# A change to a kernel

A Trainium2 kernel in raw Bass. Each change is traced through the code before it is run; then its result is given, and at the end why.

## The inputs

From the reference program:

~~~python
kernel_name = 'mk_xattn_ffn_d2_seqx_r4_3a98b7'
~~~

The reference program's inputs, by name, type and shape:

~~~text
x: float32 [4, 512, 512]
ctx_2048: float32 [4, 512, 512]
mask_BxS2_bk0: bool [4, 512]
L0_ffn_gate_w: float32 [1408, 512]
L0_ffn_up_w: float32 [1408, 512]
L0_ffn_down_w: float32 [512, 1408]
L0_ffn_gate_s: float32 [1408]
L0_ffn_up_s: float32 [1408]
L0_ffn_down_s: float32 [512]
L1_ffn_w_gate: float32 [2048, 512]
L1_ffn_w_up: float32 [2048, 512]
L1_ffn_w_down: float32 [512, 2048]
~~~

## The kernel

This version passes the check below. Parts that the changes do not touch are left out, as marked.

~~~python
import concourse.bass as bass
from concourse import mybir
from contextlib import ExitStack
T, D, B, S2 = 2048, 512, 4, 512
I0, I1 = 1408, 2048
P = 128
NT = T // P
TPB = NT // B
KD = D // P
C0, C1 = I0 // P, I1 // P
PAIRS = NT // 2
FP8_MAX, ACT_FLOOR, W_FLOOR = 448.0, 1e-4, 1e-6
Q_EPS, LN_EPS = 1e-5, 1e-5
HALF_OFFSET = 1536.0
ROUND_HALF = 2.0 ** 23 + 0x6600
ROUND_WHOLE = 2.0 ** 23 + 0x6600
# ... lines 17 to 22 left out
def fused_blocks(nc, x, ctx_t, ctx_n, mask, gate_t, up_t, down_t, gate_s, up_s, down_s,
                 wg_t, wu_t, wd_t, had512, had128, eye, half, out):
    fp32, bf16, fp16 = mybir.dt.float32, mybir.dt.bfloat16, mybir.dt.float16
# ... lines 26 to 28 left out
    AX = mybir.AxisListType
    RMAX, RADD = bass.bass_isa.ReduceOp.max, bass.bass_isa.ReduceOp.add
    with ExitStack() as ctx:
        def sb(name, shape, dt=fp32):
            return ctx.enter_context(nc.sbuf_tensor(name, shape, dt))
        def sem(name):
            return ctx.enter_context(nc.semaphore(name))
        X = sb("X", [P, NT, D])
        H512 = sb("H512", [P, KD, D], fp16)
# ... lines 38 to 47 stand in the diff
        ds_bc = sb("ds_bc", [P, D])
        one_bf = sb("one_bf", [1, P], bf16)
        ones = sb("ones", [16, P])
        one_f = ones[0:1, :]
        mbias = sb("mbias", [1, B * S2], bf16)
        vrow = sb("vrow", [1, B])
        valid = sb("valid", [P, B])
# ... lines 55 to 60 left out
        cmx = sb("cmx", [P, B, 16])
        cmx_top = sb("cmx_top", [16, B])
        cmx_diag = sb("cmx_diag", [16, B, 16])
        cinv = sb("cinv", [P, B, 16])
        csd = sb("csd", [P, B, 16])
        KB = 256
        arena = sb("arena", [P, 161 * KB])
        def cut(kb, words, dt=fp32):
            a = arena[:, int(kb * KB):int(kb * KB) + words]
            return a if dt == fp32 else a.bitcast(dt)
# ... lines 71 to 75 left out
        ctxT = cut(96, 4096).rearrange("p (e k m) -> p e k m", e=2, k=KD)
        wdq = cut(112, 4096).rearrange("p (e k m) -> p e k m", e=2, k=KD)
        a_xn = [cut(128 + 2 * u, 512) for u in range(2)]
        a_v = [cut(132 + 2 * u, 512) for u in range(2)]
        a_pow = cut(136, 512)
# ... lines 81 to 86 stand in the diff
        hh = cut(34, 2816, fp16).rearrange("p (c m) -> p c m", c=C0)
# ... lines 88 to 94 stand in the diff
        b_mark = [cut(16 + 4 * u, 1024, bf16) for u in range(2)]
        w1raw = [cut(24, 2048), cut(84, 2048)]
        Wg = cut(34, 4096, bf16).rearrange("p (k i) -> p k i", k=KD)
# ... lines 98 to 100 left out
        ctxs = cut(96, 16384).rearrange("p (e t k m) -> p e t k m", e=B, t=2, k=KD)
# ... lines 102 to 125 left out
        a_sm = sb("a_sm", [P, 2, 3, KD])
# ... lines 127 to 129 left out
        ps = ctx.enter_context(nc.psum_tensor("ps", [P, 8, 512], fp32))
        def bank(i):
            return ps[:, i, :]
        def bank4(i):
            return ps[:, i, :].rearrange("p (k m) -> p k m", k=4)
# ... lines 135 to 144 left out
        prep, ones_r, mask_r, wdq_r, eye16 = (
            sem(n) for n in ("prep", "ones_ready", "mask_ready", "wdq_ready", "eye16"))
        ds_ps, ds_r, valid_ps, valid_r = sem("ds_ps"), sem("ds_ready"), sem("valid_ps"), sem("valid_ready")
        c_amax0, c_amax, c_turned, c_top, c_all, c_small, c_scaled, c_grid = (
            sem("c_" + n) for n in ("amax0", "amax", "max_turned", "max_top", "all", "small", "scaled", "grid"))
        st_step, st_rstd = {}, {}
        for g in "abcd":
            st_step[g], st_rstd[g] = sem(g + "_stat"), sem(g + "_rstd")
        a_xn_r, a_smalls, a_v_r, a_round, a_xdq_r, a_tp, a_xT_r, a_mm, a_add = (
            sem("a_" + n) for n in ("xn_ready", "smalls", "v_ready", "rounding", "xdq_ready", "transposed", "xT_ready", "product", "added"))
        b_xn_r, b_tp, b_xh_r, b_xl_r, b_gu, b_sil_r, b_h_r, b_hh_r, b_hl_r, b_dn, b_scaled, b_add = (
            sem("b_" + n) for n in ("xn_ready", "transposed", "xh_ready", "xl_ready", "gate_up", "silu", "hidden", "hid_hi", "hid_lo", "down", "scaled", "added"))
        ctx2_in = sem("ctx2_in")
        c_xn_r, c_tp, c_xT_r, c_sc, c_neg, c_p_r, c_ptp, c_pT_r, c_ro, c_norm, c_add = (
            sem("c_" + n) for n in ("xn_ready", "transposed", "xT_ready", "scores", "neg_max", "probs", "probs_transposed", "pT_ready", "readout", "norm", "added"))
        d_xn_r, d_tp, d_xh_r, d_xl_r, d_f, d_fsm, d_fr, d_qtp, d_qT_r, d_gu, d_sil_r, d_h_r = (
            sem("d_" + n) for n in ("xn_ready", "transposed", "xh_ready", "xl_ready", "fwht", "front_smalls", "front_rounded", "q_transposed", "qT_ready", "gate_up", "silu", "hidden"))
        d_bf0, d_bfp, d_bfl = sem("d_butterfly_first"), sem("d_butterfly_pool"), sem("d_butterfly_last_tile")
        d_hl_r = sem("d_hT_low")
# ... lines 164 to 169 stand in the diff
        def tile_of(t, j):
            return t[:, bass.ds(j, 1), :].rearrange("p a d -> p (a d)")
        def wait(eng, s, v):
            if not isinstance(v, int) or v > 0:
                eng.wait_ge(s, v)
        def tiles(eng, body, lead, lag, start=None, stop=None):
# ... lines 176 to 181 left out
                    body(2 * pair + u, u)
            for k in range(end, NT + lag if stop is None else stop):
# ... lines 184 to 189 stand in the diff
            return t[:, e, :].unsqueeze(2).to_broadcast([P, 16, P])
        def at(k, n):
# ... lines 192 to 213 left out
            return w1_src[2][:, 4 * (n - 8):4 * (n - 8) + 4, :]
        @block.sync
# ... lines 216 to 222 stand in the diff
            sp.dma_start(X[:, 0, :], x_v[:, 0, :]).then_inc(x0_in[0], 16)
            for dst, src in ((mhalf[:, :], half), (I32[:, :], eye)):
                sp.dma_start(dst, src).then_inc(const_in, 16)
            sp.dma_start(X[:, 1, :], x_v[:, 1, :]).then_inc(x0_in[1], 16)
            sp.dma_start(ctxT[:, 0, 3, :], ctx_t[0][3 * P:4 * P, :]).then_inc(cT0_in[3], 16)
            sp.dma_start(X[:, 2:4, :], x_v[:, 2:4, :]).then_inc(x_in[0], 16)
# ... lines 229 to 233 left out
            sp.dma_start(H512[:, :, :], had512.rearrange("(k p) m -> p k m", p=P)).then_inc(had_in, 16)
            x_load(2)
            x_load(3)
            def w1a_load(k):
                if k >= 2:
                    sp.wait_ge(w1a_done, 3 * (k - 1))
# ... lines 240 to 251 stand in the diff
            for e in range(B):
                if e:
                    sp.wait_ge(ctx2_in, 32 * e)
                for t, src in enumerate((ctx_t, ctx_n)):
                    sp.dma_start(ctxs[:, B - 1 - e, t, :, :], src[e].rearrange("(k p) m -> p k m", p=P)).then_inc(ctx2_in, 16)
            sp.wait_ge(w1a_done, 3 * NT)
            sp.wait_ge(b_add, NT)
# ... lines 259 to 328 left out
        def _(act):
# ... lines 330 to 337 left out
            def context_back(e, b):
                act.wait_ge(c_round, rounds_by(e, b))
                for n in range(4):
                    last = nc.scalar.activation(wdq[:, e % 2, b, n * P:n * P + P], wdq[:, e % 2, b, n * P:n * P + P], ACT.Copy,
                                                scale=csd[:, e, 4 * b + n:4 * b + n + 1])
                last.then_inc(wdq_r, 1)
            def a_scale(j):
                u = j % 2
                act.wait_ge(a_smalls, 3 * j + 3)
                wait(act, a_round, 4 * j - 4)
                for b in range(KD):
                    nc.scalar.activation(a_v[u][:, b * P:b * P + P], a_xn[u][:, b * P:b * P + P], ACT.Copy,
                                         scale=a_sm[:, u, 2, b:b + 1]).then_inc(a_v_r, 1)
            def a_back(j):
                u = j % 2
                act.wait_ge(a_round, 4 * j + 4)
                wait(act, a_tp, j - 1)
                for b in range(KD):
                    nc.scalar.activation(a_xdq[u][:, b * P:b * P + P], a_q[u][:, b * P:b * P + P], ACT.Copy,
                                         scale=a_sm[:, u, 1, b:b + 1]).then_inc(a_xdq_r, 1)
            def a_evac(j):
# ... lines 359 to 367 stand in the diff
                                         accum_out=wabs[:, i, k:k + 1]).then_inc(w1a_done, 1)
            def b_evac(j):
                at = j % 4 * P
                act.wait_ge(b_tp, j + 1)
                wait(act, b_gu, C0 * (j // 2 - 1))
                nc.scalar.activation(xhT[:, :, at:at + P], bank4(2 + j % 2), ACT.Copy).then_inc(b_xh_r, 1)
            def b_silu(g, c):
                n = C0 * g + c
                act.wait_ge(b_gu, n + 1)
                wait(act, b_h_r, n - 1)
                nc.scalar.activation(b_sil[n % 2], bank(n % 2)[:, 0:2 * P], ACT.Silu, scale=gs[:, c:c + 1]).then_inc(b_sil_r, 1)
            def b_high(g, c):
                n, at = C0 * g + c, g % 2 * 2 * P
                act.wait_ge(b_h_r, n + 1)
                if c == 0:
# ... lines 383 to 434 stand in the diff
            a_scale(0)
            context_scaled(0, 1)
            context_scaled(0, 2)
            context_scaled(0, 3)
            a_scale(1)
            context_back(0, 0)
# ... lines 441 to 588 left out
        def _(dve):
# ... lines 590 to 600 left out
            def norm(g, j, u, dst, ready):
                r = room[g]
                dve.wait_ge(st_rstd[g], j + 1)
                V.tensor_scalar(dst, tile_of(X, j), mv[r][:, u, 0:1], rstd[r][:, u, :], ALU.subtract, ALU.mult).then_inc(ready, 1)
            def first_context_max(b):
                dve.wait_ge(cT0_in[b], 16)
                V.tensor_reduce(cmx[:, 0, 4 * b:4 * b + 4], ctxT[:, 0, b, :].rearrange("p (n m) -> p n m", m=P), AX.X, ALU.max,
                                apply_absolute_value=True).then_inc(c_amax0, 1)
            def context_max(e):
                dve.wait_ge(cT_in[e], 16)
# ... lines 611 to 622 stand in the diff
                w, grid = wdq[:, e % 2, b, :], ctxT[:, e % 2, b, :]
                dve.wait_ge(c_scaled, 4 * e + b + 1)
                V.tensor_scalar(grid.bitcast(i32), w.bitcast(i32), EXPONENT, None, ALU.bitwise_and).then_inc(c_grid, 1)
                dve.wait_ge(c_grid, 8 * e + 2 * b + 1)
                V.tensor_scalar(grid, grid, E4M3_LEAST, ROUND_E4M3, ALU.max, ALU.mult).then_inc(c_grid, 1)
            def context_rounding(e, b):
                w, grid = wdq[:, e % 2, b, :], ctxT[:, e % 2, b, :]
                dve.wait_ge(c_grid, 8 * e + 2 * b + 2)
                V.tensor_tensor(w, w, grid, ALU.add).then_inc(c_round, 1)
                dve.wait_ge(c_round, rounds_by(e, b) - 1)
                V.tensor_tensor(w, w, grid, ALU.subtract).then_inc(c_round, 1)
            def a_stats(j):
                if j < 2:
                    dve.wait_ge(x0_in[j], 16)
                else:
                    dve.wait_ge(x_in[j // 4], 16)
                stats("a", j, j % 2)
            def a_norm(j):
                u = j % 2
# ... lines 642 to 648 stand in the diff
                                apply_absolute_value=True).then_inc(a_smalls, 1)
                dve.wait_ge(a_smalls, n + 1)
                V.tensor_scalar(back, a, ACT_FLOOR, 1.0 / FP8_MAX, ALU.max, ALU.mult).then_inc(a_smalls, 1)
                dve.wait_ge(a_smalls, n + 2)
                V.reciprocal(to8, back).then_inc(a_smalls, 1)
            def a_grids(j):
                u, n = j % 2, 4 * j
                dve.wait_ge(a_v_r, 4 * j + 4)
                wait(dve, a_round, n)
                V.tensor_scalar(a_pow.bitcast(i32), a_v[u].bitcast(i32), EXPONENT, None, ALU.bitwise_and).then_inc(a_round, 1)
                dve.wait_ge(a_round, n + 1)
                V.tensor_scalar(a_grid, a_pow, E4M3_LEAST, ROUND_E4M3, ALU.max, ALU.mult).then_inc(a_round, 1)
            def a_rounding(j):
                u, n = j % 2, 4 * j
# ... lines 663 to 683 stand in the diff
            for b in range(KD):
                first_context_max(b)
            a_stats(1)
            context_top(0)
            a_norm(0)
            context_scales(0)
# ... lines 690 to 703 left out
            V.tensor_copy(I16[:, :], I32[:, :]).then_inc(eye16, 1)
            a_stats(2)
            a_residual(0)
            b_stats(0)
            a_norm(2)
# ... lines 709 to 717 stand in the diff
                V.tensor_scalar(mbias[:, :], mrow[:, :], 1.0, -MASKED, ALU.subtract, ALU.mult).then_inc(mask_r, 1)
            def weight_scales():
                dve.wait_ge(w1a_done, 3 * NT)
                V.tensor_reduce(wsum[:, :], wabs[:, :, :], AX.X, ALU.add).then_inc(prep, 1)
                dve.wait_ge(prep, 2)
                V.tensor_scalar(wscale[:, :], wtot[:, :], 1.0 / (D * I1), Q_EPS, ALU.mult, ALU.max).then_inc(prep, 1)
# ... lines 724 to 726 left out
            def b_hidden(g, c):
                n = C0 * g + c
                dve.wait_ge(b_sil_r, n + 1)
                wait(dve, b_hl_r, n - 1)
                V.scalar_tensor_tensor(b_h[n % 2], bank(n % 2)[:, 2 * P:4 * P], us[:, c:c + 1], b_sil[n % 2],
                                       ALU.mult, ALU.mult).then_inc(b_h_r, 1)
            def h_low(g, c):
                n, at = C0 * g + c, g % 2 * 2 * P
                dve.wait_ge(b_hh_r, n + 1)
                if c == 0:
                    wait(dve, b_dn, 2 * g - 2)
                V.tensor_tensor(hl[:, c, at:at + 2 * P], b_h[n % 2], hh[:, c, at:at + 2 * P], ALU.subtract).then_inc(b_hl_r, 1)
            def round_weights(n, u, i):
# ... lines 740 to 743 left out
                V.scalar_tensor_tensor(W1[:, bass.ds(n, 1), :].rearrange("p a w -> p (a w)"), w1raw[u], thr[:, bass.ds(i, 1)],
                                       b_mark[u], ALU.is_gt, ALU.subtract).then_inc(w1_done, 1)
            def b_down(j):
                t = j % 4
                dve.wait_ge(b_dn, j + 1)
                wait(dve, b_add, j - 1)
                V.tensor_tensor(b_tmp[t % 2], bank(6 + t % 2), ds_bc[:, :], ALU.mult).then_inc(b_scaled, 1)
# ... lines 751 to 832 stand in the diff
            def c_body(k, u):
                w = 1 - u
# ... lines 835 to 1025 left out
        def _(pe):
            M = nc.tensor.matmul
            def transposes(dst, src, eye_sb, done):
                for b in range(KD):
                    last = nc.tensor.transpose(dst[:, b, :], src[:, b * P:b * P + P], eye_sb)
                last.then_inc(done, 1)
            def a_turn(j):
# ... lines 1033 to 1062 stand in the diff
            def gate_up_b(g, c):
                n, at = C0 * g + c, g % 2 * 2 * P
                wait(pe, b_h_r, n - 1)
                for i, W in enumerate((gW, uW)):
                    order = [(part, b) for b in range(KD) for part in (xhT, xlT)]
                    if n == 0:
                        order = [(part, b) for part in (xhT, xlT) for b in range(KD)]
                    for part, b in order:
                        if n == 0 and i == 0 and b == 0:
                            pe.wait_ge(b_xh_r if part is xhT else b_xl_r, 2)
                        last = M(bank(n % 2)[:, 2 * P * i:2 * P * i + 2 * P], W[:, b, c * P:c * P + P], part[:, b, at:at + 2 * P],
                                 start=(b == 0 and part is xhT), stop=(b == KD - 1 and part is xlT))
                last.then_inc(b_gu, 1)
# ... lines 1076 to 1081 stand in the diff
                    for part in (hh, hl):
                        last = M(bank(6 + j % 2), part[:, c, at:at + P], dW[:, c, :],
# ... lines 1084 to 1123 stand in the diff
                w = 1 - u
                if on(k + 1):
                    pe.wait_ge(c_xn_r, k + 2)
                    wait(pe, c_xT_r, k)
                    transposes(bank4(w), c_xn[w], I32[:, :], c_tp)
# ... lines 1129 to 1177 left out
            def q_turn(j):
                pe.wait_ge(d_fr, j + 1)
                for b in range(KD):
                    last = nc.tensor.transpose(qT_bank[:, b, :], drh[:, b, :, 0], I16[:, :])
                last.then_inc(d_qtp, 1)
            def gate_up(k, u, n):
# ... lines 1184 to 1186 left out
                for i, W in enumerate((Wg, Wu)):
                    for b in range(KD):
                        last = M(bank(2 * (n % 2) + i), d_qT[u][:, b, :], W[:, b, D * n:D * n + D],
                                 start=(b == 0), stop=(b == KD - 1))
                last.then_inc(d_gu, 1)
            pe.wait_ge(const_in, 32)
            max_turn(0)
            pe.wait_ge(ones_r, 2)
            max_spread(0)
# ... lines 1196 to 1204 stand in the diff
            b_turn(1)
            pe.wait_ge(gu_in, 32)
            for g in range(PAIRS):
                b_group(g)
            pe.wait_ge(b_scaled, NT)
            pe.wait_ge(valid_r, 1)
# ... lines 1211 to 1345 left out
~~~

## The check

Each version is built for the chip and then run in the instruction-level simulator with its race detector on. The run must end, and the outputs must be finite and agree with the reference within bounds. A version can fail by a data race, a semaphore race, a deadlock, NaN or inf, wrong values, a read of memory that it has not written, or a refusal by the build. The simulator fills memory that was never written with NaN and refuses most reads of bytes that still belong to an earlier tile. The race detector takes semaphore waits and drains, with what follows from them, as order. Queue order serves between TensorE's matmuls and transposes, except in the row-tile case below; on another engine it does not order a compute instruction's write after an earlier compute instruction's read, whatever the distance. It also counts as data races, when nothing orders them, two engines on one PSUM bank and 32-partition quadrant, reads included; two matmuls from different row tiles of one tiling mode into one bank and quadrant; and two Pool instructions in which different Q7 cores both read or both write the same 16 partitions, the cores being counted from each operand's start partition. A wait on an engine's compute instruction covers its earlier compute instructions. Most reads of SBUF or PSUM bytes last written under another tensor's name are refused, padding included.

## Change 1, to the kernel above

~~~diff
--- before.py
+++ after.py
@@ -38,10 +38,11 @@
         I32 = sb("I32", [P, P])
         I16 = sb("I16", [P, P], fp16)
         mhalf = sb("mhalf", [P, 1])
-        bn, mv, carrier, ve, rstd = {}, {}, {}, {}, {}
+        bn, mv, carrier, ve, rstd, shift = {}, {}, {}, {}, {}, {}
         for r in ("a", "b"):
             bn[r], mv[r], carrier[r] = sb("bn_" + r, [P, 2, 6]), sb("mv_" + r, [P, 2, 2]), sb("carrier_" + r, [P, 2])
             ve[r], rstd[r] = sb("ve_" + r, [P, 2, 1]), sb("rstd_" + r, [P, 2, 1])
+            shift[r] = sb("shift_" + r, [P, 2, 1])
         room = {"a": "a", "b": "b", "c": "a", "d": "b"}
         gs = sb("gs", [P, C0])
         us = sb("us", [P, C0])
@@ -81,6 +82,8 @@
         a_grid = cut(138, 512)
         a_t = cut(140, 512)
         a_q = [cut(142 + 2 * u, 512) for u in range(2)]
+        a_qh = [cut(142 + 2 * u, 256, fp16) for u in range(2)]
+        a_xqT = [cut(150 + 2 * u, 256, fp16).rearrange("p (k m) -> p k m", k=KD) for u in range(2)]
         a_xdq = [cut(146 + 2 * u, 512) for u in range(2)]
         a_xT = [cut(150 + 2 * u, 512).rearrange("p (k m) -> p k m", k=KD) for u in range(2)]
         w1a = [cut(84 + 6 * u, 1536).rearrange("p (w m) -> p w m", w=3) for u in range(2)]
@@ -88,7 +91,8 @@
         hl = cut(45, 2816, fp16).rearrange("p (c m) -> p c m", c=C0)
         xhT = cut(56, 1024, fp16).rearrange("p (k m) -> p k m", k=KD)
         xlT = cut(60, 1024, fp16).rearrange("p (k m) -> p k m", k=KD)
-        b_xn = [cut(64 + 2 * t, 512) for t in range(4)]
+        b_xn = [cut(64 + 2 * u, 512) for u in range(2)]
+        b_xh, b_xl = ([cut(kb + u, 256, fp16) for u in range(2)] for kb in (68, 70))
         b_sil = [cut(72 + 2 * u, 256) for u in range(2)]
         b_h = [cut(76 + 2 * u, 256) for u in range(2)]
         b_tmp = [cut(80 + 2 * u, 512) for u in range(2)]
@@ -164,6 +168,10 @@
         d_htp, d_hT_r, d_y, d_Y_r, d_ysm, d_yr, d_yqtp, d_yqT_r, d_dn, d_add = (
             sem("d_" + n) for n in ("h_transposed", "hT_ready", "y_product", "odd_chunks_ready", "y_smalls", "y_rounded", "yq_transposed", "yqT_ready", "down", "added"))
         d_yq_r, d_yT = sem("d_yq_ready"), [sem("d_yT_first_half"), sem("d_yT_second_half")]
+        a_shift, b_shift = sem("a_shift"), sem("b_shift")
+        a_qT, b_hT = ([sem(f"{n}_turned{u}") for u in range(2)] for n in ("a_queue", "b_queue"))
+        a_part = sem("a_part_added")
+        c_hi_r, c_lo_r = sem("c_high"), sem("c_low")
         out_done = sem("out_done")
         x_v = x.rearrange("(t p) d -> p t d", p=P)
         out_v = out.rearrange("(t p) d -> p t d", p=P)
@@ -184,6 +192,8 @@
                 body(k, k % 2)
         def rounds_by(e, b):
             return 8 * e + 2 * b + 2
+        def context_part(e, b, low):
+            return ctxT[:, e % 2, b, :].bitcast(fp16)[:, D * low:D * low + D]
         def blocks(t, e):
             return t[:, e, :, :].rearrange("p k (n m) -> p (k n) m", m=P)
         def spread(t, e):
@@ -216,7 +226,7 @@
         def _(sp):
             def ctx_load(e):
                 if e >= 2:
-                    sp.wait_ge(wdq_r, KD * (e - 1))
+                    sp.wait_ge(a_mm, TPB * (e - 1))
                 sp.dma_start(ctxT[:, e % 2, :, :], ctx_t[e].rearrange("(k p) m -> p k m", p=P)).then_inc(cT_in[e], 16)
             def x_load(e):
                 sp.dma_start(X[:, TPB * e:TPB * e + TPB, :], x_v[:, TPB * e:TPB * e + TPB, :]).then_inc(x_in[e], 16)
@@ -240,12 +250,37 @@
                 for i in range(2):
                     sp.dma_start(w1a[k % 2][:, i, :], w1_src[i][:, k // 4, D * (k % 4):D * (k % 4) + D]).then_inc(w1a_in[k % 2], 16)
                 sp.dma_start(w1a[k % 2][:, 2, :], w1_src[2][:, k, :]).then_inc(w1a_in[k % 2], 16)
-            for k in range(NT):
-                if k == 2:
-                    ctx_load(2)
-                elif k == 5:
-                    ctx_load(3)
+            def a_turn(j):
+                u = j % 2
+                sp.wait_ge(a_round, 4 * j + 4)
+                sp.wait_ge(a_mm, j - 1)
+                sp.dma_start_transpose(a_xqT[u], a_qh[u]).then_inc(a_qT[u], 16)
+            def b_turn(j):
+                u, at = j % 2, j % 4 * P
+                sp.wait_ge(b_xh_r, j + 1)
+                wait(sp, b_gu, C0 * (j // 2 - 1))
+                sp.dma_start_transpose(xhT[:, :, at:at + P], b_xh[u]).then_inc(b_hT[u], 16)
+                sp.wait_ge(b_xl_r, j + 1)
+                sp.dma_start_transpose(xlT[:, :, at:at + P], b_xl[u]).then_inc(b_hT[u], 16)
+            def b_group(g):
+                n0, n1 = 2 * g + 2, 2 * g + 3
+                sums = (0, 0, 3, 5, 8, 10, 13, 16, 16)
+                a_turn(n0)
+                if sums[g] + 0 < sums[g + 1] and sums[g] + 0 + 2 < NT:
+                    w1a_load(sums[g] + 2)
+                a_turn(n1)
+                if sums[g] + 1 < sums[g + 1] and sums[g] + 1 + 2 < NT:
+                    w1a_load(sums[g] + 3)
+                b_turn(n0)
+                if sums[g] + 2 < sums[g + 1] and sums[g] + 2 + 2 < NT:
+                    w1a_load(sums[g] + 4)
+                b_turn(n1)
+                if g in (0, 2):
+                    ctx_load(2 + g // 2)
+            for k in range(2):
                 w1a_load(k)
+            for g in range(PAIRS - 1):
+                b_group(g)
             sp.wait_ge(mask_r, 2)
             sp.wait_ge(ds_ps, 1)
             sp.wait_ge(a_add, NT)
@@ -359,9 +394,24 @@
                 act.wait_ge(a_tp, j + 1)
                 wait(act, a_mm, j - 1)
                 nc.scalar.activation(a_xT[j % 2], bank4(4), ACT.Copy).then_inc(a_xT_r, 1)
+            def a_normal(j):
+                act.wait_ge(a_shift, j - 2)
+                wait(act, a_v_r, 4 * j - 4)
+                nc.scalar.activation(a_xn[j % 2], tile_of(X, j), ACT.Identity, bias=shift["a"][:, j % 2, :],
+                                     scale=rstd["a"][:, j % 2, :]).then_inc(a_xn_r, 1)
+            def b_normal(j):
+                u = j % 2
+                act.wait_ge(b_shift, j - 1)
+                act.wait_ge(b_xl_r, j - 1)
+                nc.scalar.activation(b_xn[u], tile_of(X, j), ACT.Identity, bias=shift["b"][:, u, :],
+                                     scale=rstd["b"][:, u, :]).then_inc(b_xn_r, 1)
+                act.wait_ge(b_xn_r, j + 1)
+                wait(act, b_hT[u], 32 * (j // 2 - 1))
+                nc.scalar.activation(b_xh[u], b_xn[u], ACT.Copy).then_inc(b_xh_r, 1)
+            def context_high(e, b):
+                act.wait_ge(wdq_r, KD * e + b + 1)
+                nc.scalar.activation(context_part(e, b, 0), wdq[:, e % 2, b, :], ACT.Copy).then_inc(c_hi_r, 1)
             def weight_sums(k):
-                if k >= NT:
-                    return
                 act.wait_ge(w1a_in[k % 2], 48 * (k // 2) + 48)
                 for i in range(3):
                     nc.scalar.activation(w1a[k % 2][:, i, :], w1a[k % 2][:, i, :], ACT.Abs,
@@ -383,52 +433,92 @@
                     wait(act, b_dn, 2 * g - 2)
                 nc.scalar.activation(hh[:, c, at:at + 2 * P], b_h[n % 2], ACT.Copy).then_inc(b_hh_r, 1)
             def b_group(g):
-                n0, n1, more = 2 * g + 2, 2 * g + 3, g + 1 < PAIRS
-                odd, e, following = g % 2 == 1, (g + 2) // 2, (g + 3) // 2
-                sums = (0, 0, 3, 5, 8, 10, 13, 16)
-                for c in range(C0):
-                    b_silu(g, c)
-                    if c >= 1:
-                        b_high(g, c - 1)
-                    if more:
-                        if c == 2:
-                            a_back(n0)
-                        if c == 4:
-                            a_evac(n0)
-                            a_scale(n1)
-                        if c == 7:
-                            a_back(n1)
-                        if c == 9:
-                            a_evac(n1)
-                        if g == 0 and c in (3, 5, 6, 9):
-                            context_scaled(1, (3, 5, 6, 9).index(c))
-                        if g == 1 and c in (3, 5):
-                            context_back(1, 2 + c // 5)
-                        if g in (3, 5) and c == 0:
-                            context_back(e, 3)
-                        if c in (0, 6, 9):
-                            k = sums[g] + (0, 6, 9).index(c)
-                            if k < sums[g + 1]:
-                                weight_sums(k)
-                    elif c == 6:
-                        act.wait_ge(valid_ps, 1)
-                        nc.scalar.activation(valid[:, :], bank(2)[:, 0:B], ACT.Copy).then_inc(valid_r, 1)
-                b_high(g, C0 - 1)
-                if more:
-                    if odd and following < B:
-                        for b in range(KD):
-                            context_scaled(following, b)
-                    elif g in (2, 4):
-                        for b in range(3):
-                            context_back(e, b)
-                    elif g == 0:
-                        context_back(1, 0)
-                    if n0 + 2 < NT:
-                        a_scale(n0 + 2)
-                    b_evac(n0)
-                    b_evac(n1)
-                    if g == 0:
-                        context_back(1, 1)
+                more, odd, e, following, n0, n1 = g + 1 < PAIRS, g % 2 == 1, (g + 2) // 2, (g + 3) // 2, 2 * g + 2, 2 * g + 3
+                sums = (0, 0, 3, 5, 8, 10, 13, 16, 16)
+                b_silu(g, 0)
+                if g in (3, 5):
+                    context_back(e, 3)
+                    context_high(e, 3)
+                if g == 0:
+                    context_high(0, 0)
+                b_silu(g, 1)
+                b_high(g, 0)
+                if g == 1:
+                    context_back(1, 2)
+                    context_high(1, 2)
+                if g == 0:
+                    context_high(0, 1)
+                b_silu(g, 2)
+                b_high(g, 1)
+                if g == 0:
+                    context_high(0, 2)
+                b_silu(g, 3)
+                b_high(g, 2)
+                if g == 1:
+                    context_back(1, 3)
+                    context_high(1, 3)
+                if g == 0:
+                    context_high(0, 3)
+                if more:
+                    a_normal(n1)
+                if g == 0:
+                    context_scaled(1, 0)
+                b_silu(g, 4)
+                b_high(g, 3)
+                if sums[g] < sums[g + 1]:
+                    weight_sums(sums[g])
+                b_silu(g, 5)
+                b_high(g, 4)
+                if more:
+                    a_scale(n1)
+                if g == 0:
+                    context_scaled(1, 1)
+                b_silu(g, 6)
+                b_high(g, 5)
+                if g == 0:
+                    context_scaled(1, 2)
+                if not more:
+                    act.wait_ge(valid_ps, 1)
+                    nc.scalar.activation(valid[:, :], bank(6)[:, 0:B], ACT.Copy).then_inc(valid_r, 1)
+                b_silu(g, 7)
+                b_high(g, 6)
+                if sums[g] + 1 < sums[g + 1]:
+                    weight_sums(sums[g] + 1)
+                b_silu(g, 8)
+                b_high(g, 7)
+                if g == 0:
+                    context_scaled(1, 3)
+                b_silu(g, 9)
+                b_high(g, 8)
+                if more:
+                    b_normal(n0)
+                b_silu(g, 10)
+                b_high(g, 9)
+                if sums[g] + 2 < sums[g + 1]:
+                    weight_sums(sums[g] + 2)
+                b_high(g, 10)
+                if more:
+                    b_normal(n1)
+                if n0 + 2 < NT:
+                    a_normal(n0 + 2)
+                    a_scale(n0 + 2)
+                if g == 0:
+                    context_back(1, 0)
+                    context_high(1, 0)
+                    context_back(1, 1)
+                    context_high(1, 1)
+                if not odd and e < B and g:
+                    context_back(e, 0)
+                    context_high(e, 0)
+                    context_back(e, 1)
+                    context_high(e, 1)
+                    context_back(e, 2)
+                    context_high(e, 2)
+                if odd and following < B:
+                    context_scaled(following, 0)
+                    context_scaled(following, 1)
+                    context_scaled(following, 2)
+                    context_scaled(following, 3)
             for b in range(KD - 1):
                 act.dma_start(ctxT[:, 0, b, :], ctx_t[0][b * P:b * P + P, :]).then_inc(cT0_in[b], 16)
             context_scaled(0, 0)
@@ -611,12 +701,12 @@
                 V.tensor_reduce(cmx[:, e, :], blocks(ctxT, e % 2), AX.X, ALU.max, apply_absolute_value=True).then_inc(c_amax, 1)
             def context_top(e):
                 dve.wait_ge(c_turned, e + 1)
-                V.tensor_reduce(cmx_top[:, e:e + 1], ps[0:16, 2, 0:P], AX.X, ALU.max).then_inc(c_top, 1)
+                V.tensor_reduce(cmx_top[:, e:e + 1], ps[0:16, 6, 0:P], AX.X, ALU.max).then_inc(c_top, 1)
                 dve.wait_ge(c_top, 2 * e + 1)
                 V.tensor_scalar(cmx_diag[:, e, :], I32[0:16, 0:16], cmx_top[:, e:e + 1], None, ALU.mult).then_inc(c_top, 1)
             def context_scales(e):
                 dve.wait_ge(c_all, e + 1)
-                V.tensor_scalar(csd[:, e, :], ps[:, 2, 256:272], W_FLOOR, 1.0 / FP8_MAX, ALU.max, ALU.mult).then_inc(c_small, 1)
+                V.tensor_scalar(csd[:, e, :], ps[:, 6, 256:272], W_FLOOR, 1.0 / FP8_MAX, ALU.max, ALU.mult).then_inc(c_small, 1)
                 dve.wait_ge(c_small, 2 * e + 1)
                 V.reciprocal(cinv[:, e, :], csd[:, e, :]).then_inc(c_small, 1)
             def context_grid(e, b):
@@ -642,7 +732,9 @@
                 wait(dve, a_v_r, 4 * j - 4)
                 wait(dve, a_xdq_r, 4 * j - 4)
                 norm("a", j, u, a_xn[u], a_xn_r)
-                n = 3 * j
+                a_smalls_of(j)
+            def a_smalls_of(j):
+                u, n = j % 2, 3 * j
                 a, back, to8 = (a_sm[:, u, i, :] for i in range(3))
                 dve.wait_ge(a_xn_r, j + 1)
                 V.tensor_reduce(a, a_xn[u].rearrange("p (b m) -> p b m", m=P), AX.X, ALU.max,
@@ -663,21 +755,43 @@
                 dve.wait_ge(a_round, n + 2)
                 V.tensor_tensor(a_t, a_v[u], a_grid, ALU.add).then_inc(a_round, 1)
                 dve.wait_ge(a_round, n + 3)
-                wait(dve, a_xdq_r, 4 * j - 4)
-                V.tensor_tensor(a_q[u], a_t, a_grid, ALU.subtract).then_inc(a_round, 1)
+                if j >= 4:
+                    dve.wait_ge(a_qT[u], 16 * (j // 2 - 1))
+                else:
+                    wait(dve, a_xdq_r, 4 * j - 4)
+                V.tensor_tensor(a_q[u] if j < 2 else a_qh[u], a_t, a_grid, ALU.subtract).then_inc(a_round, 1)
             def a_residual(j):
                 dve.wait_ge(a_mm, j + 1)
                 V.tensor_tensor(tile_of(X, j), tile_of(X, j), bank(5), ALU.add).then_inc(a_add, 1)
+            def a_parts(j, half):
+                u = j % 2
+                for b in (2 * half, 2 * half + 1):
+                    if b == 0:
+                        dve.wait_ge(a_mm, j + 1)
+                    else:
+                        dve.wait_ge(a_part, 3 * (j - 2) + b)
+                    V.scalar_tensor_tensor(tile_of(X, j), bank(2 + b), a_sm[:, u, 1, b:b + 1], tile_of(X, j),
+                                           ALU.mult, ALU.add).then_inc(a_add if b == KD - 1 else a_part, 1)
+            def center(g, j, done):
+                r, u = room[g], j % 2
+                dve.wait_ge(st_rstd[g], j + 1)
+                V.scalar_tensor_tensor(shift[r][:, u, :], mv[r][:, u, 0:1], -1.0, rstd[r][:, u, :],
+                                       ALU.mult, ALU.mult).then_inc(done, 1)
             def b_stats(j):
                 dve.wait_ge(a_add, j + 1)
                 stats("b", j, j % 2)
             def b_norm(j):
                 wait(dve, b_tp, j - 3)
-                norm("b", j, j % 2, b_xn[j % 4], b_xn_r)
+                norm("b", j, j % 2, b_xn[j % 2], b_xn_r)
+            def first_low(j):
+                dve.wait_ge(b_xh_r, j + 1)
+                V.tensor_tensor(xlT[:, :, j * P:j * P + P], bank4(2 + j), xhT[:, :, j * P:j * P + P], ALU.subtract).then_inc(b_xl_r, 1)
             def b_low(j):
-                at = j % 4 * P
                 dve.wait_ge(b_xh_r, j + 1)
-                V.tensor_tensor(xlT[:, :, at:at + P], bank4(2 + j % 2), xhT[:, :, at:at + P], ALU.subtract).then_inc(b_xl_r, 1)
+                V.tensor_tensor(b_xl[j % 2], b_xn[j % 2], b_xh[j % 2], ALU.subtract).then_inc(b_xl_r, 1)
+            def context_low(e, b):
+                dve.wait_ge(c_hi_r, KD * e + b + 1)
+                V.tensor_tensor(context_part(e, b, 1), wdq[:, e % 2, b, :], context_part(e, b, 0), ALU.subtract).then_inc(c_lo_r, 1)
             V.memset(ones[:, :], 1.0).then_inc(ones_r, 1)
             V.memset(one_bf[:, :], 1.0).then_inc(ones_r, 1)
             a_stats(0)
@@ -709,9 +823,9 @@
             b_norm(0)
             a_residual(1)
             b_stats(1)
-            b_low(0)
+            first_low(0)
             b_norm(1)
-            b_low(1)
+            first_low(1)
             def mask_rows():
                 dve.wait_ge(row_in, 64)
                 V.tensor_reduce(vrow[:, :], mrow[:, :].rearrange("p (e m) -> p e m", e=B), AX.X, ALU.max).then_inc(mask_r, 1)
@@ -751,82 +865,128 @@
                 dve.wait_ge(b_scaled, j + 1)
                 V.tensor_tensor(tile_of(X, j), tile_of(X, j), b_tmp[t % 2], ALU.add).then_inc(b_add, 1)
             def b_group(g):
-                n0, n1, more = 2 * g + 2, 2 * g + 3, g + 1 < PAIRS
-                odd, e, following = g % 2 == 1, (g + 2) // 2, (g + 3) // 2
-                for c in range(C0):
-                    if c == 0 and g:
-                        b_down(2 * g - 1)
-                    b_hidden(g, c)
-                    if c >= 1:
-                        h_low(g, c - 1)
-                    if more:
-                        if c == 0:
-                            a_grids(n0)
-                        if c == 1:
-                            a_rounding(n0)
-                        if c == 2:
-                            a_stats(n1)
-                        if c == 3:
-                            a_norm(n1)
-                        if c == 5:
-                            a_grids(n1)
-                        if c == 6:
-                            a_rounding(n1)
-                        if c == 7:
-                            a_residual(n0)
-                            b_stats(n0)
-                        if c == 9:
-                            b_norm(n0)
-                        if g == 0:
-                            if c == 0:
-                                context_top(1)
-                            if c == 2:
-                                context_scales(1)
-                            if c == 4:
-                                context_grid(1, 0)
-                            if c == 8:
-                                context_rounding(1, 0)
-                            if c == 10:
-                                context_grid(1, 1)
-                        elif g == 1 and c in (2, 4):
-                            context_rounding(1, 1 + c // 2)
-                        elif not odd and e < B:
-                            if c in (4, 6, 8):
-                                context_grid(e, c // 2 - 2)
-                                context_rounding(e, c // 2 - 2)
-                        if odd and following < B:
-                            if c == 6:
-                                context_max(following)
-                            if c == 9:
-                                context_top(following)
-                        if g == 6 and c == 6:
-                            mask_rows()
-                    elif c == 2:
-                        weight_scales()
-                h_low(g, C0 - 1)
+                more, odd, e, following, n0, n1 = g + 1 < PAIRS, g % 2 == 1, (g + 2) // 2, (g + 3) // 2, 2 * g + 2, 2 * g + 3
+                if more:
+                    a_grids(n0)
+                    a_rounding(n0)
+                if g:
+                    b_down(2 * g - 1)
+                b_hidden(g, 0)
+                if g == 0:
+                    context_top(1)
+                if g in (3, 5):
+                    context_low(e, 3)
+                if g == 1:
+                    context_rounding(1, 2)
+                    context_rounding(1, 3)
+                if g == 0:
+                    context_low(0, 0)
+                b_hidden(g, 1)
+                h_low(g, 0)
+                if g == 0:
+                    context_low(0, 1)
+                    context_low(0, 2)
+                if more:
+                    a_stats(n1)
+                if g == 1:
+                    context_low(1, 2)
+                b_hidden(g, 2)
+                h_low(g, 1)
+                if g == 0:
+                    context_scales(1)
+                    context_low(0, 3)
+                if more:
+                    center("a", n1, a_shift)
+                if g == 1:
+                    context_low(1, 3)
+                if not more:
+                    weight_scales()
+                b_hidden(g, 3)
+                h_low(g, 2)
+                if more:
+                    a_smalls_of(n1)
+                if not odd and e < B and g:
+                    context_grid(e, 0)
+                    context_rounding(e, 0)
+                b_hidden(g, 4)
+                h_low(g, 3)
+                if g == 0:
+                    context_grid(1, 0)
+                if more:
+                    a_parts(n0, 0)
+                b_hidden(g, 5)
+                h_low(g, 4)
+                if more:
+                    a_grids(n1)
+                if not odd and e < B and g:
+                    context_grid(e, 1)
+                    context_rounding(e, 1)
+                if more:
+                    a_parts(n0, 1)
+                b_hidden(g, 6)
+                h_low(g, 5)
+                if more:
+                    b_stats(n0)
+                    a_rounding(n1)
+                if g == 6:
+                    mask_rows()
+                b_hidden(g, 7)
+                h_low(g, 6)
+                if odd and following < B:
+                    context_max(following)
+                if g == 0:
+                    context_rounding(1, 0)
+                b_hidden(g, 8)
+                h_low(g, 7)
+                if more:
+                    center("b", n0, b_shift)
+                if odd and following < B:
+                    context_top(following)
+                if not odd and e < B and g:
+                    context_grid(e, 2)
+                    context_rounding(e, 2)
+                b_hidden(g, 9)
+                h_low(g, 8)
+                if more:
+                    a_parts(n1, 0)
+                    b_low(n0)
+                if g == 0:
+                    context_grid(1, 1)
+                b_hidden(g, 10)
+                h_low(g, 9)
+                if more:
+                    a_parts(n1, 1)
+                h_low(g, 10)
                 if odd and following < B:
                     context_scales(following)
                 if more:
-                    a_residual(n1)
                     b_stats(n1)
-                    if n0 + 2 < NT:
-                        a_stats(n0 + 2)
-                    b_norm(n1)
-                    if n0 + 2 < NT:
-                        a_norm(n0 + 2)
-                    if g == 0:
-                        context_rounding(1, 1)
-                        dve.wait_ge(ds_r, 1)
-                    elif not odd and e < B:
-                        context_grid(e, 3)
-                    b_low(n0)
+                if n0 + 2 < NT:
+                    a_stats(n0 + 2)
+                if more:
+                    center("b", n1, b_shift)
+                if n0 + 2 < NT:
+                    center("a", n0 + 2, a_shift)
+                if more:
                     b_low(n1)
+                if n0 + 2 < NT:
+                    a_smalls_of(n0 + 2)
+                if g == 0:
+                    context_rounding(1, 1)
+                    context_grid(1, 2)
+                    context_grid(1, 3)
+                    context_low(1, 0)
+                    context_low(1, 1)
+                if not odd and e < B and g:
+                    context_grid(e, 3)
+                    context_rounding(e, 3)
+                    context_low(e, 0)
+                    context_low(e, 1)
+                    context_low(e, 2)
+                if g == 0:
+                    dve.wait_ge(ds_r, 1)
+                if more:
                     b_down(2 * g)
-                    if g == 0:
-                        context_grid(1, 2)
-                        context_grid(1, 3)
-                    elif not odd and e < B:
-                        context_rounding(e, 3)
             context_max(1)
             for g in range(PAIRS):
                 b_group(g)
@@ -1033,30 +1193,41 @@
                 pe.wait_ge(a_xdq_r, 4 * j + 4)
                 wait(pe, a_xT_r, j)
                 transposes(bank4(4), a_xdq[j % 2], I32[:, :], a_tp)
-            def a_product(j):
-                e, u = j // 4, j % 2
+            def first_product(j):
                 pe.wait_ge(a_xT_r, j + 1)
                 wait(pe, a_add, j)
                 for b in range(KD):
-                    if e == 0 or j % 4 == 0:
-                        pe.wait_ge(wdq_r, KD * e + b + 1)
-                    last = M(bank(5), a_xT[u][:, b, :], wdq[:, e % 2, b, :], start=(b == 0), stop=(b == KD - 1))
+                    if j == 0:
+                        pe.wait_ge(wdq_r, b + 1)
+                    last = M(bank(5), a_xT[j][:, b, :], wdq[:, 0, b, :], start=(b == 0), stop=(b == KD - 1))
+                last.then_inc(a_mm, 1)
+            def a_product(j):
+                e, u = j // 4, j % 2
+                pe.wait_ge(a_qT[u], 16 * (j // 2))
+                pe.wait_ge(a_add, j)
+                for b in range(KD):
+                    if j == 2 or j % 4 == 0:
+                        pe.wait_ge(c_lo_r, KD * e + b + 1)
+                    for low in range(2):
+                        last = M(bank(2 + b), a_xqT[u][:, b, :], context_part(e, b, low), start=(low == 0), stop=(low == 1))
                 last.then_inc(a_mm, 1)
             def max_turn(e):
                 if e == 0:
                     pe.wait_ge(c_amax0, KD)
                 else:
                     pe.wait_ge(c_amax, e)
-                nc.tensor.transpose(ps[0:16, 2, 0:P], cmx[:, e, :], I32[:, :]).then_inc(c_turned, 1)
+                if e >= 2:
+                    pe.wait_ge(b_scaled, 4 * e - 7)
+                nc.tensor.transpose(ps[0:16, 6, 0:P], cmx[:, e, :], I32[:, :]).then_inc(c_turned, 1)
             def max_spread(e):
                 pe.wait_ge(c_top, 2 * e + 2)
-                M(ps[:, 2, 256:272], ones[:, :], cmx_diag[:, e, :], start=True, stop=True).then_inc(c_all, 1)
+                M(ps[:, 6, 256:272], ones[:, :], cmx_diag[:, e, :], start=True, stop=True).then_inc(c_all, 1)
             def b_turn(j):
                 pe.wait_ge(b_xn_r, j + 1)
                 wait(pe, b_xl_r, j - 1)
-                if j % 2 == 0:
-                    pe.wait_ge(c_small, 2 * (1 if j == 2 else min((j + 4) // 4, B - 1) if j else 0) + 2)
-                transposes(bank4(2 + j % 2), b_xn[j % 4], I32[:, :], b_tp)
+                if j == 0:
+                    pe.wait_ge(c_small, 2)
+                transposes(bank4(2 + j % 2), b_xn[j % 2], I32[:, :], b_tp)
             def fill_wait(spare, n):
                 for _ in range(n):
                     M(bank(spare)[:, 0:P], I32[:, :], I32[:, :], start=True, stop=True)
@@ -1076,6 +1247,8 @@
             def b_down(j):
                 g, at = j // 2, j % 4 * P
                 wait(pe, b_scaled, j - 1)
+                if j == 0 or j % 4 == 2 and (j + 6) // 4 < B:
+                    pe.wait_ge(c_small, 2 * max((j + 6) // 4, 1) + 2)
                 for c in range(C0):
                     if j % 2 == 0:
                         pe.wait_ge(b_hl_r, C0 * g + c + 1)
@@ -1084,40 +1257,41 @@
                                  start=(c == 0 and part is hh), stop=(c == C0 - 1 and part is hl))
                 last.then_inc(b_dn, 1)
             def b_group(g):
-                n0, n1, more = 2 * g + 2, 2 * g + 3, g + 1 < PAIRS
-                odd, following = g % 2 == 1, (g + 3) // 2
+                more, odd, following, n0, n1 = g + 1 < PAIRS, g % 2 == 1, (g + 3) // 2, 2 * g + 2, 2 * g + 3
                 if g:
-                    pe.wait_ge(b_xl_r, 2 * g + 2)
-                for c in range(C0):
-                    gate_up_b(g, c)
-                    if more:
-                        if c == 4:
-                            a_turn(n0)
-                        if c == 6:
-                            a_product(n0)
-                        if g == 0 and c == 2:
-                            max_spread(1)
-                        if c == 9:
-                            a_turn(n1)
-                        if c == 10:
-                            a_product(n1)
-                        if g == 0 and c == 0:
-                            max_turn(1)
-                        if odd and following < B and c == 8:
-                            max_turn(following)
-                        if odd and following < B and c == 10:
-                            max_spread(following)
-                    elif c == 4:
-                        pe.wait_ge(mask_r, 2)
-                        M(bank(2)[:, 0:B], one_f, vrow[:, :], start=True, stop=True).then_inc(valid_ps, 1)
+                    for u in range(2):
+                        pe.wait_ge(b_hT[u], 32 * g)
+                gate_up_b(g, 0)
+                if g == 0:
+                    max_turn(1)
+                gate_up_b(g, 1)
+                gate_up_b(g, 2)
+                if g == 0:
+                    max_spread(1)
+                gate_up_b(g, 3)
+                gate_up_b(g, 4)
+                if not more:
+                    pe.wait_ge(mask_r, 2)
+                    M(bank(6)[:, 0:B], one_f, vrow[:, :], start=True, stop=True).then_inc(valid_ps, 1)
+                if more:
+                    a_product(n0)
+                gate_up_b(g, 5)
+                gate_up_b(g, 6)
+                gate_up_b(g, 7)
+                gate_up_b(g, 8)
+                if odd and following < B:
+                    max_turn(following)
+                if more:
+                    a_product(n1)
+                gate_up_b(g, 9)
+                gate_up_b(g, 10)
+                if odd and following < B:
+                    max_spread(following)
                 if g == 0:
                     pe.wait_ge(dn_in, 16)
                     pe.wait_ge(ds_r, 1)
                 b_down(2 * g)
-                if more:
-                    b_turn(n0)
-                    b_turn(n1)
-                else:
+                if not more:
                     c_body(-1, 1)
                 b_down(2 * g + 1)
             def c_body(k, u):
@@ -1196,9 +1370,9 @@
             pe.wait_ge(row_in, 64)
             M(bank(7), one_f, ds_row[:, :], start=True, stop=True).then_inc(ds_ps, 1)
             a_turn(0)
-            a_product(0)
+            first_product(0)
             a_turn(1)
-            a_product(1)
+            first_product(1)
             pe.wait_ge(eye16, 1)
             b_turn(0)
             fill_wait(0, 12)
~~~

### Trace

1. Hunks in order.
 - `shift[r]` [P,2,1] for rooms a and b.
 - Arena views: `a_qh` at 142/144 and `a_xqT` at 150/152 (fp16, 1 KB each); `b_xn` at 64/66; `b_xh` at 68/69; `b_xl` at 70/71.
 - Nine semaphores; `context_part`, the two fp16 halves of a `ctxT` block.
 - SP: `ctx_load` gate, transposing DMAs `a_turn`/`b_turn`, interleaved `w1a_load`.
 - ACT: `a_normal`, `b_normal`, `context_high`, unrolled `b_group`, `valid` from bank 6.
 - DVE: `context_top`/`context_scales` on bank 6, split `a_smalls_of`, fp16 `a_qh`, `a_parts` on banks 2 to 5, `center`, `first_low`, `b_low`, `context_low`, unrolled `b_group`.
 - PE: `first_product`, `a_product` on banks 2 to 5, `max_turn`/`max_spread` on bank 6, new `b_down` gate, unrolled `b_group`.

2. Are the new views within their bytes? 256 words are 1 KB, so `b_xh` takes 68 to 70 and `b_xl` 70 to 72, below `b_sil` at 72. `a_qh[u]` and `a_xqT[u]` lie in the bytes of `a_q[u]` and `a_xT[u]`. All belong to tensor `arena`. The space growth is a few bytes.

3. Queue tiles. `a_rounding(2)` writes `a_qh[0]` after `a_xdq_r` 4, so tile 0's `a_back` has read it. Tile 3 waits 8. Tile 4 waits `a_qT[0]` 16, which is tile 2's DMA; tile 14 waits 96, the count after tile 12. `a_turn(2)` waits `a_mm` 1, so `a_xT[0]` is free. `a_product(2)` waits 16, tile 4 waits 32, tile 14 waits 112. Each matches its count. A second transfer on `a_qT[u]` cannot start before the first has been waited for.

4. DMA transposes are 2-byte, go to SBUF, and are issued from SP only. The Trainium skill (DMA: Bandwidth & Descriptors) warns of two transposing streams; the printed code has one. fp16 holds an e4m3 value exactly.

5. `b_turn` raises `b_hT[u]` by 32 per tile. PE waits `32 * g`, the value after tile 2g+u. `b_xh[0]` at j=4 is rewritten after 32, both transfers of tile 2. `b_low(4)` has no wait of its own on `b_hT`: can it overwrite `b_xl[0]` too early? It waits `b_xh_r` 5, and ACT gave that after waiting 32. `xhT` slot 0 at j=4 waits `b_gu` 11, after group 0 finished reading.

6. Semaphores fed by two engines: `a_xn_r` takes 3 from DVE and then ACT's; `a_normal(3)` waits `a_shift` 1, issued after `a_smalls_of(2)` had seen 3. `b_xn_r` takes 2 from DVE, then ACT after `b_shift` 1. The increments are ordered.

7. Same-engine writes after reads on DVE. `center(g, j)` reads `mv[u]`, and `stats` of j+2 rewrites it. For a, `a_smalls_of(j)` waits `a_xn_r` j+1, which ACT gave after `a_shift` j-2, hence after `center`. For b, `b_low(j)` does so through `b_xh_r`. Both stand before the j+2 statistics, which protects `shift` and `rstd` against ACT's reads as well. `a_sm[:,0,1]` is read by `a_parts(2)` and rewritten by `a_smalls_of(4)`; `b_stats(2)` waits `a_add` 3 in between. The removed `a_xdq_r` 8 wait at tile 3 is replaced by `a_xn_r` 4, an ACT instruction after `a_back(1)`.

8. `a_parts` counts: tile 2 waits `a_part` 1, 2, 3; tile 3 waits 4, 5, 6. Its fourth add raises `a_add`. `a_product(3)` waits `a_add` 3 before touching banks 2 to 5. `a_product(2)` waits `a_add` 2; banks 2 and 3 were last read by `b_evac` and `first_low`, and PE waited `b_xl_r` 2 in `gate_up_b(0,0)`. No bank meets two engines here.

9. Bank 6. `max_turn(2)` in g=1 waits `b_scaled` 1 (tile 0 read). `max_turn(3)` in g=3 waits 5 (tile 4 read). `b_down` at j=0, 2, 6 waits `c_small` 4, 6, 8, after `context_scales(1)`, `(2)`, `(3)`. The `valid` matmul in g=7 has only `mask_r`: is tile 12's read finished? PE's `gate_up_b(7,4)` waited `b_h_r` 80, a DVE instruction after `b_down(12)`. `b_down(14)` then overwrites bank 6 without `valid_r`; `gate_up_b(7,10)` waited `b_h_r` 86, which needs `b_silu(7,8)`, and ACT's `valid` copy stands before that. Closed by transitive order.

10. Context split. `context_high` waits `wdq_r`, which follows `c_round`, so the grid bytes are no longer read. `context_low` waits `c_hi_r`. Order is e=0 blocks 0 to 3, (1,0), (1,1), then (1,2), (1,3), and for e=2 three at the end of g=2 and the fourth in g=3; `KD * e + b + 1` fits. `a_product(4)` waits `c_lo_r` 5 to 8. `ctx_load(2)` waits `a_mm` 4 and `ctx_load(3)` waits 8, the last uses of each half. The waits of `context_scaled` are left out; its data dependence on `context_scales(e)` places it after `context_low(e-2)` on DVE.

11. Deadlock in g=0. ACT reaches `context_high(0,3)` after `b_high(0,2)`; DVE has issued `b_hidden(0,2)` before waiting on it. `a_normal(3)` needs `center` 3, which DVE issues next; DVE then waits `a_xn_r` 4 after `b_hidden(0,3)` and `h_low(0,2)`, and ACT has passed both. `a_product(2)` needs `c_lo_r` 4 and `a_qT[0]`, neither needing `gate_up_b(0,5)`. `b_normal(2)` follows `b_high(0,8)`, and `b_low(2)` follows `h_low(0,8)`. At the tail, `b_normal(3)`, `a_normal(4)` and `a_scale(4)` need `center` b3, `center` a4 and `a_smalls_of(4)`, in DVE's order.

12. SP in g=3: `w1a_load(7)` waits `w1a_done` 18, `weight_sums(5)` after `b_high(3,3)`; `a_turn(9)` comes later still. `weight_sums(7)` after `b_high(3,9)` finds its load. In g=6 load 15 waits `weight_sums(13)`; all 16 sums are done before `weight_scales`.

13. Values: `to8` scales in and `back` multiplies each block's product, matching the old path. Two fp16 halves keep at most about 22 bits of `wdq`. `ACT.Identity` with bias and scale pointers gives (x-mean)·rstd up to one rounding. Statistics order a(n1), b(n0), b(n1), a(n0+2) is unchanged for the left-out rstd producer.

14. Later overlays: `ctxs` at 96 to 160 waits `a_add` NT, past every product and transpose. Waits in left-out code on `b_tp` or `a_xdq_r` are not visible.

15. No fault is found. The riskiest access is the bank 6 `valid` read against `b_down(14)`, closed by PE's wait on `b_h_r` 86. The forecast is a pass, with some doubt left for the new transposing DMA form and left-out waits.

Verdict before the run: it passes the check (chance of passing: 80 in 100).

### Result

The version passed the check.

## Why change 1 passed

A near version deadlocked:

~~~text
DeadlockException: Deadlock detected!
simulate(): machine quiescent with 58 timeline(s) still parked — deadlock:
  core 0 I-2595: parked on SemWait { wait: SyncWait { sync_type: semaphore, id: 156, ant_name: Some("a_xdq_ready"), wait_mode: sem_ge_imm, wait_value: Some(12), wait_reg: None }, receive_overhead_ns: 11 }
  core 0 I-403: parked on SemWait { wait: SyncWait { sync_type: semaphore, id: 144, ant_name: Some("a_stat"), wait_mode: sem_ge_imm, wait_value: Some(24), wait_reg: None }, receive_overhead_ns: 35 }
[cut]
~~~

From that version to this one:

~~~diff
--- before.py
+++ after.py
@@ -756,7 +756,8 @@
                 V.tensor_tensor(a_t, a_v[u], a_grid, ALU.add).then_inc(a_round, 1)
                 dve.wait_ge(a_round, n + 3)
-                wait(dve, a_xdq_r, 4 * j - 4)
                 if j >= 4:
                     dve.wait_ge(a_qT[u], 16 * (j // 2 - 1))
+                else:
+                    wait(dve, a_xdq_r, 4 * j - 4)
                 V.tensor_tensor(a_q[u] if j < 2 else a_qh[u], a_t, a_grid, ALU.subtract).then_inc(a_round, 1)
             def a_residual(j):
~~~

The likeliest break was the guard on `a_q`/`a_qh` in `a_rounding`. Change 1 removes `a_back(n0)` and `a_back(n1)` from ACT's `b_group`, so in the printed lines nothing raises `a_xdq_r` for tiles 2 to 15. At four increments a tile, tiles 0 and 1 give 8.

The passing lines are `if j >= 4: dve.wait_ge(a_qT[u], 16 * (j // 2 - 1))` and `else: wait(dve, a_xdq_r, 4 * j - 4)`. Tiles 2 and 3 ask 4 and 8, which protect `a_q[0]` and `a_q[1]` from being overwritten before `a_back` has read them. Tile 4 asks `a_qT[0]` 16, the transposing DMA of tile 2; tile 14 asks 96, the one of tile 12.

The near version kept `wait(dve, a_xdq_r, 4 * j - 4)` for every tile. At j = 4 it asks 12, and its message shows I-2595 parked on `a_xdq_ready` with `wait_value: Some(12)`. The `a_stat` wait for 24 is likely a consequence: DVE, stuck in `a_rounding(4)`, issues no further statistics. The consumer's code is left out.

The rule comes from the code and the message: a wait needs enough increments from the instructions that remain.

The trace in hindsight. The forecast was right. Step 3 decided it: it ran the guard at tiles 2, 3, 4 and 14 and got `a_xdq_r` 4 and 8, then `a_qT` 16 and 96, all of which recount correctly. It did not say that `a_xdq_r` stops at 8, which is what the near version met. Step 7 rested on the left-out start of ACT's stream for `a_back(1)`, step 10 on the left-out waits of `context_scaled`, and step 13 on the left-out `rstd` producer. The pass settles for the simulator the doubts of steps 14 and 15 about left-out waits and the transposing DMA; on the chip this is not run.

To carry over. When a change removes the instructions that raise a semaphore for later tiles, list each remaining wait on it and compare its value at every tile after the removal with the total still raised.
